# Transformer layer with latent attention and a gated feed-forward network

A Trainium2 kernel in raw Bass, and a series of changes to it. Each change is traced through the code, then its result is given.

The kernel runs one transformer layer over 16 batches of 512 rows, and `schedule` has every engine call `steps(a, f, p)`, which handles the attention of batch `a`, the feed-forward of batch `f` and the projections of batch `p` together. Two calls fill this three-stage pipeline, a `Fori` runs its steady part, and two calls drain it. `sp` issues the DMAs, `pe` does matmuls and transposes into the eight banks of `ps`, `act` copies and applies Exp, Silu and Gelu, `dve` does norms, rotations and reductions, and `pool` does the power and part of the bf16 split. Several buffers share bytes, for example `xt` lies in the first two rows of `hid_a` and `probs` lies in `hid_b`. Only counting semaphores order the engines, with waits whose counts grow with the batch number.

## The inputs

The reference program's inputs, by name, type and shape:

~~~text
L0_attn_x: float32 [16, 512, 256]
L0_attn_wq: float32 [256, 256]
L0_attn_w_down: float32 [256, 128]
L0_attn_wk_up: float32 [128, 256]
L0_attn_wv_up: float32 [128, 256]
L0_attn_wo: float32 [256, 256]
L0_ffn_w1_w: float32 [1024, 256]
L0_ffn_w1_s: float32 [1024]
L0_ffn_w2_w: float32 [1024, 256]
L0_ffn_w2_s: float32 [1024]
L0_ffn_h1_w: float32 [1024, 1024]
L0_ffn_h1_s: float32 [1024]
L0_ffn_h2_w: float32 [1024, 1024]
L0_ffn_h2_s: float32 [1024]
L0_ffn_w3_w: float32 [256, 1024]
L0_ffn_w3_s: float32 [256]
~~~

## The kernel

This version passes the check below.

~~~python
from contextlib import ExitStack
import numpy as np
import concourse.bass as bass
from concourse import mybir
F32 = mybir.dt.float32
BF16 = mybir.dt.bfloat16
ALU = mybir.AluOpType
ACT = mybir.ActivationFunctionType
AX = mybir.AxisListType
P = 128
B, T, E = 16, 512, 256
L = E // 2
H, D = 16, 16
F = 1024
PAGE = 64
TT = T // P
KE = E // P
KF = F // P
HG = 4
NG = H // HG
VW = D + 1
COL = 32
EPS = 1e-5
SCALE = float(D) ** -0.5
MASKED = -1e30
ROWS_QK = 7 * D
ROW_MASK = ROWS_QK
ROW_MAX = ROW_MASK + TT
Q_STACK = ((0, 0, 1), (0, 1, 1), (0, 2, 1), (1, 3, 1), (1, 4, 1), (1, 5, 1), (2, 6, 1))
K_STACK = ((0, 0, 3), (0, 3, 3), (0, 6, 1))
STACKS = 16 * (len(Q_STACK) + len(K_STACK))
WEIGHT_LOADS = 11
LN = TT + 7
STEPS = NG * TT
def program(nc, x, wq, wd, wk, wv, wo, w1, s1, w2, s2, h1, sh1, h2, sh2, w3, s3,
            cos, sin, qconst, kconst, ident, identb, out):
    scratch = nc.dram_tensor("qk_parts", [2, 3, 2, P, T], BF16).ap()
    max_scratch = nc.dram_tensor("max_parts", [3 * H, T], BF16).ap()
    with ExitStack() as ctx:
        def sb(name, shape, dt=F32):
            return ctx.enter_context(nc.sbuf_tensor(name, shape, dt))
        def sem(name):
            return ctx.enter_context(nc.semaphore(name))
        w1_sb, w2_sb = sb("w1_sb", [P, KE, F]), sb("w2_sb", [P, KE, F])
        h1_sb, h2_sb = sb("h1_sb", [P, KF, F]), sb("h2_sb", [P, KF, F])
        w3_sb = sb("w3_sb", [P, KF, E])
        wq_sb, wo_sb = sb("wq_sb", [P, KE, E]), sb("wo_sb", [P, KE, E])
        wd_sb = sb("wd_sb", [P, KE, L])
        wk_sb, wv_sb = sb("wk_sb", [P, E]), sb("wv_sb", [P, E])
        cos_sb, sin_sb = sb("cos_sb", [P, T]), sb("sin_sb", [P, T])
        s_sb = sb("s_sb", [P, 4, KF])
        s3_sb = sb("s3_sb", [P, E])
        id_sb, idb_sb = sb("id_sb", [P, P]), sb("idb_sb", [P, P], BF16)
        half = sb("half", [P, TT])
        qs, ks = sb("qs", [P, H, T], BF16), sb("ks", [P, H, T], BF16)
        v_sb = sb("v_sb", [P, TT, H, VW])
        rot = sb("rot", [P, 2, 2, T])
        parts = sb("parts", [P, 2, 3, T], BF16)
        mx, mr = sb("mx", [P, TT, H]), sb("mr", [P, TT, H])
        ms = sb("ms", [P, TT, 8, H], BF16)
        rsum = sb("rsum", [P, TT, HG])
        on = sb("on", [P, TT, E])
        x1n, x1o = sb("x1n", [P, TT, E]), sb("x1o", [P, TT, E])
        turned = sb("turned", [P, KE, T])
        hid_a, hid_b = sb("hid_a", [P, KF, T]), sb("hid_b", [P, KF, T])
        probs = hid_b[:, :, :].rearrange("p (s h) t -> p s h t", s=2)
        tmp = sb("tmp", [P, 2, T])
        xt = hid_a[:, 0:TT * E // T, :].rearrange("p a (b e) -> p (a b) e", e=E)
        og = rot[:, 1, 1, :]
        mt = parts[0:3 * H, 0, 0, :]
        xnT = rot[:, 0, :, :]
        latT = rot[:, 1, 0, :]
        stage = tmp[:, :, :].rearrange("p a (b e) -> p (a b) e", e=E)
        st = [sb(f"st{n}", [P, TT, 6]) for n in range(4)]
        mv = [sb(f"mv{n}", [P, 3, TT]) for n in range(4)]
        rs = [sb(f"rs{n}", [P, TT]) for n in range(4)]
        ps = ctx.enter_context(nc.psum_tensor("ps", [P, 8, T], F32))
        ps_mt = ps[:, 4, :].bitcast(BF16)[:, 0:T]
        weights_in, wffn_in, const_in, pool_const = (sem(n) for n in
                                                     ("weights_in", "wffn_in", "const_in", "pool_const"))
        sums_clear, max_out = sem("sums_clear"), sem("max_out")
        scratch_in = [sem(f"scratch_in{n}") for n in range(2)]
        x_in, xr_in, stack_in, mrow_in, out_done = (
            sem(n) for n in ("x_in", "xr_in", "stack_in", "mrow_in", "out_done"))
        stats = [sem(f"stats{n}") for n in range(4)]
        rstd = [sem(f"rstd{n}") for n in range(4)]
        xn_ready, x1_kept, x1_part, x1_ready, xn2_ready, y_done, out_ready = (
            sem(n) for n in ("xn_ready", "x1_kept", "x1_part", "x1_ready", "xn2_ready", "y_done", "out_ready"))
        xT_ps, lat_ps, qk_ps, v_ps, xT_sb, lat_sb, v_sbs = (
            sem(n) for n in ("xT_ps", "lat_ps", "qk_ps", "v_ps", "xT_sb", "lat_sb", "v_sbs"))
        terms, rotated, high_done, rest_done, mid_done, parts_ready = (
            sem(n) for n in ("terms", "rotated", "high_done", "rest_done", "mid_done", "parts_ready"))
        mx_ps, mx_used, msplit, mT_ps, mT_sb = (
            sem(n) for n in ("mx_ps", "mx_used", "msplit", "mT_ps", "mT_sb"))
        st_ps, exp_done, av_done, o_sb, o_ps, r_done, on_done = (
            sem(n) for n in ("st_ps", "exp_done", "av_done", "o_sb", "o_ps", "r_done", "on_done"))
        onT_ps, onT_sb, wo_ps, x2T_ps, x2T_sb = (
            sem(n) for n in ("onT_ps", "onT_sb", "wo_ps", "x2T_ps", "x2T_sb"))
        l1_ps, silu_done, g1_done, l2_ps, g2_done, l3_ps, g3_done, w3_ps, w3_used = (
            sem(n) for n in ("l1_ps", "silu_done", "g1_done", "l2_ps", "g2_done", "l3_ps", "g3_done",
                             "w3_ps", "w3_used"))
        def schedule(eng, steps):
            steps(None, None, 0)
            steps(0, None, 1)
            with eng.Fori(1, B - 1) as i:
                steps(i, i - 1, i + 1)
            steps(B - 1, B - 2, None)
            steps(None, B - 1, None)
        def later(b):
            return not (isinstance(b, int) and b == 0)
        block = ctx.enter_context(nc.Block())
        @block.sync
        def _(sp):
            def load_weights():
                for dst, src in ((wq_sb, wq), (wd_sb, wd), (wo_sb, wo)):
                    sp.dma_start(dst[:], src.rearrange("(k p) n -> p k n", p=P)).then_inc(weights_in, 16)
                for dst, src in ((wk_sb, wk), (wv_sb, wv), (cos_sb, cos), (sin_sb, sin)):
                    sp.dma_start(dst[:], src).then_inc(weights_in, 16)
                for dst, src in ((qs, qconst), (ks, kconst)):
                    sp.dma_start(dst[ROWS_QK:P, :, :],
                                 src.unsqueeze(1).to_broadcast([P - ROWS_QK, H, T])).then_inc(weights_in, 16)
                for dst, src in ((id_sb, ident), (idb_sb, identb)):
                    sp.dma_start(dst[:], src).then_inc(weights_in, 16)
                for n, s in enumerate((s1, s2, sh1, sh2)):
                    sp.dma_start(s_sb[:, n, :], s).then_inc(wffn_in, 16)
                sp.dma_start(s3_sb[:], s3.to_broadcast([P, E])).then_inc(wffn_in, 16)
                for dst, src in ((w1_sb, w1), (w2_sb, w2), (h1_sb, h1), (h2_sb, h2), (w3_sb, w3)):
                    sp.dma_start(dst[:], src.rearrange("(k p) n -> p k n", p=P)).then_inc(wffn_in, 16)
            def batch(dram, b):
                return dram[bass.ds(b, 1)].rearrange("a (t p) e -> p (a t) e", p=P)
            def load_x(b, f):
                if f is not None:
                    sp.wait_ge(w3_ps, TT * f)
                elif later(b):
                    sp.wait_ge(xT_ps, b)
                sp.dma_start(xt, batch(x, b)).then_inc(x_in, 16)
            def reload_x(b):
                if later(b):
                    sp.wait_ge(x1_kept, b)
                sp.dma_start(x1n[:], batch(x, b)).then_inc(xr_in, 16)
            def stacks(b):
                for n in range(4):
                    if n == 0 and later(b):
                        sp.wait_ge(stack_in, STACKS * b)
                    sp.wait_ge(parts_ready, 4 * b + n + 1)
                    sp.dma_start(scratch[n // 2, :, n % 2].rearrange("c p t -> p c t"),
                                 parts[:, n % 2]).then_inc(scratch_in[n % 2], 16)
                    if n % 2:
                        if n == 1 and later(b):
                            sp.wait_ge(av_done, STEPS * b)
                        for half_ in range(2):
                            sp.wait_ge(scratch_in[half_], 32 * b + 8 * (n + 1))
                        rows = scratch[n // 2].rearrange("c a (d h) t -> (c a d) (h t)", h=H)
                        for at, to, k in Q_STACK if n == 1 else K_STACK:
                            dst = (qs, ks)[n // 2][to * D:(to + k) * D].rearrange("p h t -> p (h t)")
                            sp.dma_start(dst, rows[at * D:(at + k) * D]).then_inc(stack_in, 16)
            def max_rows(b):
                sp.wait_ge(mT_sb, b + 1)
                sp.dma_start(max_scratch, mt).then_inc(max_out, 16)
                sp.wait_ge(max_out, 16 * (b + 1))
                sp.dma_start(qs[ROW_MAX:ROW_MAX + 3].rearrange("p h t -> p (h t)"),
                             max_scratch.rearrange("(r h) t -> r (h t)", h=H)).then_inc(mrow_in, 16)
            def store(b):
                sp.wait_ge(out_ready, b + 1)
                sp.dma_start(batch(out, b), stage).then_inc(out_done, 16)
            def steps(a, f, p):
                if p is not None:
                    load_x(p, f)
                    if not later(p):
                        load_weights()
                if a is not None:
                    reload_x(a)
                if p is not None:
                    stacks(p)
                    max_rows(p)
                if f is not None:
                    store(f)
            schedule(sp, steps)
            sp.wait_ge(out_done, 16 * B)
        @block.gpsimd
        def _(pool):
            def inverse_deviation(n, b):
                pool.wait_ge(stats[n], LN * (b + 1))
                nc.gpsimd.tensor_tensor(rs[n][:], mv[n][:, 2, :], half[:], ALU.pow).then_inc(rstd[n], 1)
            def split_rest(b, n):
                s = n % 2
                pool.wait_ge(high_done, 4 * b + n + 1)
                nc.gpsimd.tensor_tensor(rot[:, s, 1, :], rot[:, s, 0, :], parts[:, s, 0, :],
                                        ALU.subtract).then_inc(rest_done, 1)
                pool.wait_ge(rest_done, 4 * b + n + 1)
                pool.wait_ge(mid_done, 4 * b + n + 1)
                nc.gpsimd.tensor_tensor(parts[:, s, 2, :], rot[:, s, 1, :], parts[:, s, 1, :],
                                        ALU.subtract).then_inc(parts_ready, 1)
            def steps(a, f, p):
                if p is not None:
                    inverse_deviation(0, p)
                if p is not None:
                    for n in range(4):
                        split_rest(p, n)
                if a is not None:
                    inverse_deviation(1, a)
                    inverse_deviation(2, a)
                if f is not None:
                    inverse_deviation(3, f)
            nc.gpsimd.memset(half[:], -0.5).then_inc(pool_const, 1)
            nc.gpsimd.memset(v_sb[:], 1.0).then_inc(pool_const, 1)
            pool.wait_ge(pool_const, 1)
            schedule(pool, steps)
        @block.scalar
        def _(act):
            def evac_xT(b):
                act.wait_ge(xT_ps, b + 1)
                if later(b):
                    act.wait_ge(parts_ready, 4 * b)
                nc.scalar.copy(xnT, ps[:, 6:8, :]).then_inc(xT_sb, 1)
            def evac_lat(b):
                act.wait_ge(lat_ps, b + 1)
                nc.scalar.copy(latT, ps[:, 2, :]).then_inc(lat_sb, 1)
            def evac_v(b):
                act.wait_ge(v_ps, b + 1)
                if not later(b):
                    act.wait_ge(pool_const, 2)
                nc.scalar.copy(v_sb[:, :, :, 0:D],
                               ps[:, 0:2, :].rearrange("p a (b h d) -> p (a b) h d", b=2, d=D)).then_inc(v_sbs, 1)
            def split_high(b, n):
                s = n % 2
                act.wait_ge(rotated, 4 * b + n + 1)
                if n >= 2 or later(b):
                    act.wait_ge(scratch_in[s], 32 * b + 16 * (n // 2))
                nc.scalar.copy(parts[:, s, 0, :], rot[:, s, 0, :]).then_inc(high_done, 1)
                act.wait_ge(rest_done, 4 * b + n + 1)
                nc.scalar.copy(parts[:, s, 1, :], rot[:, s, 1, :]).then_inc(mid_done, 1)
            def keep_x1(b):
                act.wait_ge(x1_ready, b + 1)
                if later(b):
                    act.wait_ge(out_ready, b)
                nc.scalar.copy(x1o[:], x1n[:]).then_inc(x1_kept, 1)
            def exps(b):
                for u in range(2 * STEPS):
                    g, k = u // 2, u // 2 % TT
                    n = T - P * k
                    act.wait_ge(st_ps, 2 * STEPS * b + u + 1)
                    if g >= 2:
                        act.wait_ge(av_done, STEPS * b + g - 1)
                    elif later(b):
                        act.wait_ge(av_done, STEPS * b + g - 1)
                    two = slice(2 * (u % 2), 2 * (u % 2) + 2)
                    nc.scalar.activation(probs[:, g % 2, two, 0:n], ps[:, two, 0:n], ACT.Exp,
                                         scale=SCALE).then_inc(exp_done, 1)
            def evac_onT(b):
                act.wait_ge(onT_ps, b + 1)
                nc.scalar.copy(turned[:], ps[:, 4:6, :]).then_inc(onT_sb, 1)
            def evac_x2T(b):
                act.wait_ge(x2T_ps, b + 1)
                nc.scalar.copy(turned[:], ps[:, 4:6, :]).then_inc(x2T_sb, 1)
            def evac_mT(b):
                act.wait_ge(mT_ps, b + 1)
                if later(b):
                    act.wait_ge(mrow_in, 16 * b)
                nc.scalar.copy(mt, ps_mt[0:3 * H]).then_inc(mT_sb, 1)
            def silu(b, m):
                act.wait_ge(l1_ps, 8 * b + m + 1)
                if m < 2 and later(b):
                    act.wait_ge(out_done, 16 * b)
                elif m >= 2:
                    act.wait_ge(g1_done, 8 * b + m - 1)
                nc.scalar.activation(tmp[:, m % 2, :], ps[:, 2 * (m % 2), :], ACT.Silu,
                                     scale=s_sb[:, 0, m:m + 1]).then_inc(silu_done, 1)
            def gelu(b, m, ready, dst, n, done):
                act.wait_ge(ready, 8 * b + m + 1)
                nc.scalar.activation(dst[:, m, :], ps[:, m % 4, :], ACT.Gelu,
                                     scale=s_sb[:, n, m:m + 1]).then_inc(done, 1)
            def steps(a, f, p):
                if f is not None:
                    keep_x1(f)
                if a is not None:
                    exps(a)
                if p is not None:
                    evac_xT(p)
                    evac_lat(p)
                    evac_v(p)
                for m in range(KF):
                    if f is not None:
                        silu(f, m)
                    if p is not None and m % 2 == 1:
                        split_high(p, m // 2)
                if a is not None:
                    evac_onT(a)
                if f is not None:
                    for m in range(KF):
                        gelu(f, m, l2_ps, hid_b, 2, g2_done)
                if a is not None:
                    evac_x2T(a)
                if f is not None:
                    for m in range(KF):
                        gelu(f, m, l3_ps, hid_a, 3, g3_done)
                if p is not None:
                    evac_mT(p)
            act.wait_ge(wffn_in, 160)
            schedule(act, steps)
        @block.vector
        def _(dve):
            def mean_variance(n, b, tiles):
                for t in range(TT):
                    nc.vector.bn_stats(st[n][:, t, :], tiles(t)).then_inc(stats[n], 1)
                mean, square = st[n][:, :, 1::3], st[n][:, :, 2::3]
                dve.wait_ge(stats[n], LN * b + TT)
                nc.vector.tensor_tensor(mv[n][:, 0, :], mean[:, :, 0], mean[:, :, 1], ALU.add).then_inc(stats[n], 1)
                nc.vector.tensor_tensor(mv[n][:, 1, :], mean[:, :, 0], mean[:, :, 1], ALU.subtract).then_inc(stats[n], 1)
                nc.vector.tensor_tensor(mv[n][:, 2, :], square[:, :, 0], square[:, :, 1], ALU.add).then_inc(stats[n], 1)
                dve.wait_ge(stats[n], LN * b + TT + 3)
                nc.vector.tensor_scalar(mv[n][:, 0, :], mv[n][:, 0, :], 0.5, None, ALU.mult).then_inc(stats[n], 1)
                nc.vector.tensor_scalar(mv[n][:, 2, :], mv[n][:, 2, :], 1.0 / E, EPS, ALU.mult,
                                        ALU.add).then_inc(stats[n], 1)
                nc.vector.scalar_tensor_tensor(out=mv[n][:, 1, :], in0=mv[n][:, 1, :], scalar=0.25,
                                               in1=mv[n][:, 1, :], op0=ALU.mult, op1=ALU.mult).then_inc(stats[n], 1)
                dve.wait_ge(stats[n], LN * b + TT + 6)
                nc.vector.tensor_tensor(mv[n][:, 2, :], mv[n][:, 2, :], mv[n][:, 1, :], ALU.add).then_inc(stats[n], 1)
            def normalise(n, b, dst, tiles, done):
                dve.wait_ge(rstd[n], b + 1)
                for t in range(TT):
                    nc.vector.tensor_scalar(dst(t), tiles(t), mv[n][:, 0, t:t + 1], rs[n][:, t:t + 1],
                                            ALU.subtract, ALU.mult).then_inc(done, 1)
            def norm_x(b):
                dve.wait_ge(x_in, 16 * b + 16)
                mean_variance(0, b, lambda t: xt[:, t, :])
                normalise(0, b, lambda t: xt[:, t, :], lambda t: xt[:, t, :], xn_ready)
            def heads_out(b):
                for g in range(NG):
                    dve.wait_ge(av_done, STEPS * b + TT * (g + 1))
                    if g or later(b):
                        dve.wait_ge(o_ps, NG * b + g)
                    nc.vector.tensor_copy(og, ps[:, 4, :]).then_inc(o_sb, 1)
                    dve.wait_ge(o_ps, NG * b + g + 1)
                    if g or later(b):
                        dve.wait_ge(on_done, NG * b + g)
                    heads = ps[:, 5, :].rearrange("p (t h c) -> p t h c", t=TT, c=COL)
                    nc.vector.reciprocal(rsum[:], heads[:, :, :, D]).then_inc(r_done, 1)
                    dve.wait_ge(r_done, NG * b + g + 1)
                    if g == 0 and later(b):
                        dve.wait_ge(x2T_ps, b)
                    nc.vector.tensor_tensor(
                        on[:, :, g * HG * D:(g + 1) * HG * D].rearrange("p t (h d) -> p t h d", d=D),
                        heads[:, :, :, 0:D], rsum[:].unsqueeze(3).to_broadcast([P, TT, HG, D]),
                        ALU.mult).then_inc(on_done, 1)
            def rotate(b, n):
                s, bank = n % 2, 4 + 2 * (n // 2)
                dve.wait_ge(qk_ps, 2 * b + n // 2 + 1)
                if n == 0:
                    dve.wait_ge(v_ps, b + 1)
                if n >= 2:
                    dve.wait_ge(parts_ready, 4 * b + n - 1)
                first, second = ((cos_sb, sin_sb), (sin_sb, cos_sb))[n % 2]
                nc.vector.tensor_tensor(rot[:, s, 0, :], ps[:, bank, :], first[:], ALU.mult).then_inc(terms, 1)
                nc.vector.tensor_tensor(rot[:, s, 1, :], ps[:, bank + 1, :], second[:], ALU.mult).then_inc(terms, 1)
                dve.wait_ge(terms, 8 * b + 2 * n + 2)
                nc.vector.tensor_tensor(rot[:, s, 0, :], rot[:, s, 0, :], rot[:, s, 1, :],
                                        (ALU.subtract, ALU.add)[n % 2]).then_inc(rotated, 1)
            def gate(b, m):
                dve.wait_ge(silu_done, 8 * b + m + 1)
                nc.vector.scalar_tensor_tensor(out=hid_a[:, m, :], in0=ps[:, 2 * (m % 2) + 1, :],
                                               scalar=s_sb[:, 1, m:m + 1], in1=tmp[:, m % 2, :],
                                               op0=ALU.mult, op1=ALU.mult).then_inc(g1_done, 1)
            def attn_norms(b):
                dve.wait_ge(wo_ps, b + 1)
                proj = lambda t: ps[:, 6 + t // 2, (t % 2) * E:(t % 2 + 1) * E]
                mean_variance(1, b, proj)
                normalise(1, b, lambda t: on[:, t, :], proj, x1_part)
                dve.wait_ge(x1_part, TT * (b + 1))
                dve.wait_ge(xr_in, 16 * (b + 1))
                nc.vector.tensor_tensor(x1n[:], x1n[:], on[:], ALU.add).then_inc(x1_ready, 1)
                dve.wait_ge(x1_ready, b + 1)
                mean_variance(2, b, lambda t: x1n[:, t, :])
                normalise(2, b, lambda t: on[:, t, :], lambda t: x1n[:, t, :], xn2_ready)
            def head_max(b, h2, t):
                u = TT * h2 + t
                n = P * (t + 1)
                dve.wait_ge(mx_ps, 32 * b + u + 1)
                two = slice(4 + 2 * (u % 2), 6 + 2 * (u % 2))
                nc.vector.tensor_reduce(mx[:, t, 2 * h2:2 * h2 + 2], ps[:, two, 0:n], AX.X,
                                        ALU.max).then_inc(mx_used, 1)
            def split_max(b):
                dve.wait_ge(mx_used, 32 * (b + 1))
                nc.vector.tensor_scalar(ms[:, :, 0, :], mx[:], -1.0, None, ALU.mult).then_inc(msplit, 1)
                dve.wait_ge(msplit, 4 * b + 1)
                nc.vector.scalar_tensor_tensor(out=mr[:], in0=mx[:], scalar=-1.0, in1=ms[:, :, 0, :],
                                               op0=ALU.mult, op1=ALU.subtract).then_inc(msplit, 1)
                dve.wait_ge(msplit, 4 * b + 2)
                nc.vector.tensor_copy(ms[:, :, 1, :], mr[:]).then_inc(msplit, 1)
                dve.wait_ge(msplit, 4 * b + 3)
                nc.vector.tensor_tensor(ms[:, :, 2, :], mr[:], ms[:, :, 1, :], ALU.subtract).then_inc(msplit, 1)
            def ffn_norm(b):
                for t in range(TT):
                    dve.wait_ge(w3_ps, TT * b + t + 1)
                    nc.vector.tensor_tensor(stage[:, t, :], ps[:, t, 0:E], s3_sb[:], ALU.mult).then_inc(w3_used, 1)
                dve.wait_ge(w3_used, TT * (b + 1))
                mean_variance(3, b, lambda t: stage[:, t, :])
                normalise(3, b, lambda t: stage[:, t, :], lambda t: stage[:, t, :], y_done)
                dve.wait_ge(y_done, TT * (b + 1))
                dve.wait_ge(x1_kept, b + 1)
                nc.vector.tensor_tensor(stage, stage, x1o[:], ALU.add).then_inc(out_ready, 1)
            def steps(a, f, p):
                if p is not None:
                    norm_x(p)
                if a is not None:
                    heads_out(a)
                for m in range(KF):
                    if f is not None:
                        gate(f, m)
                    if p is not None and m % 2 == 1:
                        rotate(p, m // 2)
                if a is not None:
                    attn_norms(a)
                if p is not None:
                    for h2 in range(H // 2):
                        for t in range(TT):
                            head_max(p, h2, t)
                    split_max(p)
                if f is not None:
                    ffn_norm(f)
            nc.vector.memset(ps[:, 4, :], 0.0).then_inc(sums_clear, 1)
            nc.vector.memset(ms[:], 0.0).then_inc(sums_clear, 1)
            dve.wait_ge(sums_clear, 2)
            dve.wait_ge(weights_in, WEIGHT_LOADS * 16)
            dve.wait_ge(wffn_in, 160)
            schedule(dve, steps)
        @block.tensor
        def _(pe):
            def transposes(src, bank):
                for k in range(KE):
                    for t in range(TT):
                        last = nc.tensor.transpose(ps[:, bank + k, t * P:(t + 1) * P],
                                                   src[:, t, k * P:(k + 1) * P], id_sb[:])
                return last
            def project(b, a):
                pe.wait_ge(xn_ready, TT * (b + 1))
                transposes(xt, 6).then_inc(xT_ps, 1)
                pe.wait_ge(xT_sb, b + 1)
                for k in range(KE):
                    last = nc.tensor.matmul(ps[:, 2, :], wd_sb[:, k, :], xnT[:, k, :], start=(k == 0), stop=(k == KE - 1))
                last.then_inc(lat_ps, 1)
                if a is not None:
                    pe.wait_ge(on_done, NG * (a + 1))
                for half_ in range(2):
                    for k in range(KE):
                        last = nc.tensor.matmul(ps[:, 4 + half_, :], wq_sb[:, k, half_ * P:(half_ + 1) * P], xnT[:, k, :],
                                                start=(k == 0), stop=(k == KE - 1))
                last.then_inc(qk_ps, 1)
                pe.wait_ge(lat_sb, b + 1)
                for half_ in range(2):
                    last = nc.tensor.matmul(ps[:, 6 + half_, :], wk_sb[:, half_ * P:(half_ + 1) * P], latT,
                                            start=True, stop=True)
                last.then_inc(qk_ps, 1)
                for t in range(TT):
                    last = nc.tensor.matmul(ps[:, t // 2, (t % 2) * E:(t % 2 + 1) * E], latT[:, t * P:(t + 1) * P],
                                            wv_sb[:], start=True, stop=True)
                last.then_inc(v_ps, 1)
            def scores(b, gk):
                g, k = gk // TT, gk % TT
                n = T - P * k
                for two in range(2):
                    u = 2 * gk + two
                    if u >= 2 or later(b):
                        pe.wait_ge(exp_done, 2 * STEPS * b + u - 1)
                    for h in range(2):
                        head = g * HG + 2 * two + h
                        last = nc.tensor.matmul(ps[:, 2 * two + h, 0:n], ks[:, head, k * P:(k + 1) * P],
                                                qs[:, head, k * P:T], start=True, stop=True)
                    last.then_inc(st_ps, 1)
            def weigh(b, gk):
                g, k = gk // TT, gk % TT
                n = T - P * k
                pe.wait_ge(exp_done, 2 * (STEPS * b + gk + 1))
                if k == 0 and (g or later(b)):
                    pe.wait_ge(o_sb, NG * b + g)
                for h in range(HG):
                    last = nc.tensor.matmul(ps[h * COL:h * COL + VW, 4, k * P:T], v_sb[:, k, g * HG + h, :],
                                            probs[:, gk % 2, h, 0:n], start=(k == 0), stop=(k == TT - 1),
                                            skip_group_check=True)
                last.then_inc(av_done, 1)
            def turn_group(b, g):
                pe.wait_ge(o_sb, NG * b + g + 1)
                if g or later(b):
                    pe.wait_ge(on_done, NG * b + g)
                for t in range(TT):
                    last = nc.tensor.transpose(ps[:, 5, t * P:(t + 1) * P], og[:, t * P:(t + 1) * P], id_sb[:])
                last.then_inc(o_ps, 1)
            def attention(b, f_before):
                pe.wait_ge(stack_in, STACKS * (b + 1))
                pe.wait_ge(mrow_in, 16 * (b + 1))
                pe.wait_ge(v_sbs, b + 1)
                if f_before is not None:
                    pe.wait_ge(w3_used, TT * f_before)
                scores(b, 0)
                for gk in range(STEPS):
                    if gk + 1 < STEPS:
                        scores(b, gk + 1)
                    weigh(b, gk)
                    if gk % TT == 1 and gk > TT:
                        turn_group(b, gk // TT - 1)
                turn_group(b, NG - 1)
            def gated(b):
                pe.wait_ge(x2T_sb, b + 1)
                for m in range(KF):
                    if m >= 2:
                        pe.wait_ge(g1_done, 8 * b + m - 1)
                    for w, bank in ((w1_sb, 0), (w2_sb, 1)):
                        for k in range(KE):
                            last = nc.tensor.matmul(ps[:, 2 * (m % 2) + bank, :], w[:, k, m * P:(m + 1) * P],
                                                    turned[:, k, :], start=(k == 0), stop=(k == KE - 1))
                    last.then_inc(l1_ps, 1)
            def hidden(b, m, w, src, ready, own, done):
                pe.wait_ge(ready, 8 * (b + 1))
                if m >= 4:
                    pe.wait_ge(own, 8 * b + m - 3)
                for k in range(KF):
                    last = nc.tensor.matmul(ps[:, m % 4, :], w[:, k, m * P:(m + 1) * P], src[:, k, :],
                                            start=(k == 0), stop=(k == KF - 1))
                last.then_inc(done, 1)
            def output(b):
                pe.wait_ge(g3_done, 8 * (b + 1))
                for t in range(TT):
                    for k in range(KF):
                        last = nc.tensor.matmul(ps[:, t, 0:E], hid_a[:, k, t * P:(t + 1) * P], w3_sb[:, k, :],
                                                start=(k == 0), stop=(k == KF - 1))
                    last.then_inc(w3_ps, 1)
            def attn_out(b):
                pe.wait_ge(on_done, NG * (b + 1))
                transposes(on, 4).then_inc(onT_ps, 1)
                pe.wait_ge(onT_sb, b + 1)
                for t in range(TT):
                    for k in range(KE):
                        last = nc.tensor.matmul(ps[:, 6 + t // 2, (t % 2) * E:(t % 2 + 1) * E],
                                                turned[:, k, t * P:(t + 1) * P], wo_sb[:, k, :],
                                                start=(k == 0), stop=(k == KE - 1))
                last.then_inc(wo_ps, 1)
            def turn_x2(b):
                pe.wait_ge(xn2_ready, TT * (b + 1))
                transposes(on, 4).then_inc(x2T_ps, 1)
            def max_scores(b, h2):
                pe.wait_ge(stack_in, STACKS * (b + 1))
                for t in range(TT):
                    u = TT * h2 + t
                    n = P * (t + 1)
                    if u >= 2 or later(b):
                        pe.wait_ge(mx_used, 32 * b + u - 1)
                    for h in range(2):
                        head = 2 * h2 + h
                        last = nc.tensor.matmul(ps[:, 4 + 2 * (u % 2) + h, 0:n],
                                                qs[0:ROW_MAX, head, t * P:(t + 1) * P], ks[0:ROW_MAX, head, 0:n],
                                                start=True, stop=True)
                    last.then_inc(mx_ps, 1)
            def turn_max(b):
                pe.wait_ge(msplit, 4 * (b + 1))
                for t in range(TT):
                    last = nc.tensor.transpose(ps_mt[:, t * P:(t + 1) * P], ms[:, t].rearrange("p r h -> p (r h)"),
                                               idb_sb[:])
                last.then_inc(mT_ps, 1)
            def steps(a, f, p):
                if a is not None:
                    attention(a, f)
                if p is not None:
                    project(p, a)
                if f is not None:
                    if a is None:
                        pe.wait_ge(w3_used, TT * f)
                    else:
                        pe.wait_ge(exp_done, 2 * STEPS * (a + 1))
                    if p is not None:
                        pe.wait_ge(v_sbs, p + 1)
                        pe.wait_ge(lat_sb, p + 1)
                    gated(f)
                if a is not None:
                    if p is not None:
                        pe.wait_ge(terms, 8 * (p + 1))
                    attn_out(a)
                if f is not None:
                    for m in range(KF):
                        hidden(f, m, h1_sb, hid_a, g1_done, g2_done, l2_ps)
                if a is not None:
                    turn_x2(a)
                    pe.wait_ge(x2T_sb, a + 1)
                for m in range(KF):
                    if f is not None:
                        hidden(f, m, h2_sb, hid_b, g2_done, g3_done, l3_ps)
                    if p is not None:
                        if m == 0 and a is None:
                            pe.wait_ge(terms, 8 * (p + 1))
                        max_scores(p, m)
                if p is not None:
                    turn_max(p)
                    pe.wait_ge(mT_sb, p + 1)
                if f is not None:
                    output(f)
            pe.wait_ge(sums_clear, 1)
            pe.wait_ge(weights_in, WEIGHT_LOADS * 16)
            pe.wait_ge(wffn_in, 160)
            schedule(pe, steps)
def tables():
    inv = 1.0 / 10000.0 ** (np.arange(0, D, 2, dtype=np.float32) / D)
    ang = np.outer(np.arange(T, dtype=np.float32), inv)
    cos, sin = (np.repeat(f(ang).astype(np.float32).T, H, axis=0) for f in (np.cos, np.sin))
    tile, page = np.arange(T) // P, np.arange(T) // PAGE % 2
    q, k = np.zeros((2, P - ROWS_QK, T), np.float32)
    for t in range(TT):
        q[t] = MASKED * ((tile == t) & (page == 0))
        k[t] = (tile == t) & (page == 1)
    k[TT:TT + 3] = 1.0
    return cos, sin, q, k
def kernel(L0_attn_x, L0_attn_wq, L0_attn_w_down, L0_attn_wk_up, L0_attn_wv_up, L0_attn_wo,
           L0_ffn_w1_w, L0_ffn_w1_s, L0_ffn_w2_w, L0_ffn_w2_s, L0_ffn_h1_w, L0_ffn_h1_s,
           L0_ffn_h2_w, L0_ffn_h2_s, L0_ffn_w3_w, L0_ffn_w3_s):
    import ml_dtypes
    import concourse.bacc as bacc
    from concourse.bass_utils import run_bass_kernel_spmd
    cols = np.arange(E).reshape(H, D // 2, 2).transpose(2, 1, 0).reshape(E)
    cos, sin, qconst, kconst = tables()
    per_tile = lambda s: np.asarray(s).reshape(KF, P).T
    data = dict(
        x=L0_attn_x, wq=np.asarray(L0_attn_wq)[:, cols], wd=L0_attn_w_down,
        wk=np.asarray(L0_attn_wk_up)[:, cols], wv=L0_attn_wv_up, wo=L0_attn_wo,
        w1=np.asarray(L0_ffn_w1_w).T, s1=per_tile(L0_ffn_w1_s), w2=np.asarray(L0_ffn_w2_w).T,
        s2=per_tile(L0_ffn_w2_s), h1=np.asarray(L0_ffn_h1_w).T, sh1=per_tile(L0_ffn_h1_s),
        h2=np.asarray(L0_ffn_h2_w).T, sh2=per_tile(L0_ffn_h2_s), w3=np.asarray(L0_ffn_w3_w).T,
        s3=np.asarray(L0_ffn_w3_s).reshape(1, E), cos=cos, sin=sin,
        qconst=qconst.astype(ml_dtypes.bfloat16), kconst=kconst.astype(ml_dtypes.bfloat16),
        ident=np.eye(P, dtype=np.float32), identb=np.eye(P, dtype=ml_dtypes.bfloat16))
    nc = bacc.Bacc("TRN2", target_bir_lowering=False, num_devices=1)
    arrays = {f"in_{n}": np.ascontiguousarray(a) for n, a in data.items()}
    args = [nc.dram_tensor(n, a.shape, mybir.dt.from_np(a.dtype), kind="ExternalInput").ap()
            for n, a in arrays.items()]
    args.append(nc.dram_tensor("out", (B, T, E), F32, kind="ExternalOutput").ap())
    program(nc, *args)
    return run_bass_kernel_spmd(nc, [arrays], core_ids=[0]).results[0]["out"]
~~~

## The check

Each version is built for the chip and then run in the instruction-level simulator with its race detector on. The run must end, and the outputs must be finite and agree with the reference within bounds. A version can fail by a data race (a PSUM bank conflict among them), a semaphore race, a deadlock, NaN or inf, wrong values, a read of memory that it has not written, or a refusal by the build. The simulator fills memory that was never written with NaN and refuses most reads of bytes that still belong to an earlier tile.

## Change 1, to the kernel above

~~~diff
--- before.py
+++ after.py
@@ -102,7 +102,8 @@
         def schedule(eng, steps):
             steps(None, None, 0)
             steps(0, None, 1)
-            with eng.Fori(1, B - 1) as i:
+            steps(1, 0, 2)
+            with eng.Fori(2, B - 1) as i:
                 steps(i, i - 1, i + 1)
             steps(B - 1, B - 2, None)
             steps(None, B - 1, None)
@@ -129,7 +130,7 @@
             def batch(dram, b):
                 return dram[bass.ds(b, 1)].rearrange("a (t p) e -> p (a t) e", p=P)
             def load_x(b, f):
-                if f is not None:
+                if f is not None and later(f):
                     sp.wait_ge(w3_ps, TT * f)
                 elif later(b):
                     sp.wait_ge(xT_ps, b)
@@ -489,7 +490,7 @@
                 pe.wait_ge(stack_in, STACKS * (b + 1))
                 pe.wait_ge(mrow_in, 16 * (b + 1))
                 pe.wait_ge(v_sbs, b + 1)
-                if f_before is not None:
+                if f_before is not None and later(f_before):
                     pe.wait_ge(w3_used, TT * f_before)
                 scores(b, 0)
                 for gk in range(STEPS):
~~~

The change runs `steps(1, 0, 2)` ahead of the `Fori`, which now starts at 2, and gives `load_x` and `attention` a `later(...)` test that bypasses their `w3_ps` and `w3_used` waits at batch 0. Two things are to be checked: whether the load of batch 2 into `xt` is ordered after every earlier access of `hid_a`, and whether `scores(1, 0)` finds its `ps` banks free without the `w3_used` wait.

In the peeled call `load_x(2, 0)`, `f` is the integer 0, so `later(f)` is false and `elif later(b)` emits a wait for `xT_ps` at 2. `xt` is rows 0 and 1 of `hid_a`, touched so far by two loads, `norm_x` and `transposes(xt, 6)` of batches 0 and 1. The second `xT_ps` increment sits on the last transpose of batch 1, behind `xn_ready` at 8, and the Trainium skill's page "PSUM — Partial Sum Buffer" states that matmuls complete in program order. The first feed-forward write, `gate(0, 0)`, stands behind `norm_x(2)` and its wait for `x_in` at 48. The load is ordered on both sides.

`scores(1, 0)` writes banks 0 to 3. `weigh(0, 15)` already made `pe` wait for `exp_done` at 32, all of `exps(0)`. `project(1, 0)` waited for `lat_sb` at 2, which frees bank 2, and `attention` waits for `v_sbs` at 2, which frees banks 0 and 1. The first `output` ends this same step, so the bypassed `w3_used` count, 4 * 0, covered no read.

Verdict: it passes the check.

Result: the version passed the check.

## Change 2, to the kernel above

~~~diff
--- before.py
+++ after.py
@@ -108,6 +108,8 @@
             steps(None, B - 1, None)
         def later(b):
             return not (isinstance(b, int) and b == 0)
+        def stand_alone(eng):
+            eng.wait_ge(pool_const, 1)
         block = ctx.enter_context(nc.Block())
         @block.sync
         def _(sp):
@@ -131,12 +133,12 @@
             def load_x(b, f):
                 if f is not None:
                     sp.wait_ge(w3_ps, TT * f)
-                elif later(b):
-                    sp.wait_ge(xT_ps, b)
+                    stand_alone(sp)
                 sp.dma_start(xt, batch(x, b)).then_inc(x_in, 16)
             def reload_x(b):
                 if later(b):
                     sp.wait_ge(x1_kept, b)
+                    stand_alone(sp)
                 sp.dma_start(x1n[:], batch(x, b)).then_inc(xr_in, 16)
             def stacks(b):
                 for n in range(4):
~~~

The change removes the `xT_ps` wait from `load_x` and adds a wait for `pool_const` at 1, through `stand_alone`, in `load_x` and `reload_x`. Two things are to be checked: whether the load of batch 1 into `xt` is ordered after `transposes(xt, 6)` of batch 0, and whether `pool_const` reaches 1 without depending on anything that `sp` issues after its first `stand_alone` wait.

`load_x(1, None)` now issues its DMA with no wait of its own. Ahead of it on `sp` stands `stacks(0)`, which waits for `parts_ready` at 1. That increment needs `high_done`, which needs `rotated`, which needs `qk_ps` at 1. The matmuls behind `qk_ps` follow `pe.wait_ge(xT_sb, b + 1)`, and `evac_xT(0)` gives `xT_sb` only after `xT_ps` at 1, the increment on the last of the eight transposes. The Trainium skill's page "TensorE: Matmul & The Clock Gate" states that matmuls complete in program order, so all eight have read `xt`. The in-place `norm_x(0)` is older still, through `xn_ready` at 4.

`pool_const` is raised by the two memsets of `half` and `v_sb`, the first instructions of `pool`, with no wait ahead of them. Nothing lowers it, so it reaches 2 and stays there. The first `stand_alone` wait comes in the first `Fori` pass, since `reload_x(0)` skips its branch. It depends on nothing from `sp`, and the `w3_ps` and `x1_kept` waits still precede their DMAs.

Verdict: it passes the check.

Result: the version passed the check.

## Change 3, on top of change 1

~~~diff
--- before.py
+++ after.py
@@ -102,8 +102,7 @@
         def schedule(eng, steps):
             steps(None, None, 0)
             steps(0, None, 1)
-            steps(1, 0, 2)
-            with eng.Fori(2, B - 1) as i:
+            with eng.Fori(1, B - 1) as i:
                 steps(i, i - 1, i + 1)
             steps(B - 1, B - 2, None)
             steps(None, B - 1, None)
~~~

The change removes the separate `steps(1, 0, 2)` call and starts the `Fori` at 1 again, keeping the `later(...)` tests in `load_x` and `attention`. Two things are to be checked: whether `later` is true for the loop's `i - 1`, so that the `w3_ps` and `w3_used` waits are emitted, and whether those waits hold the right counts on the pass where `i` is 1.

`later` returns `not (isinstance(b, int) and b == 0)`. Inside `with eng.Fori(1, B - 1) as i` the index is a run-time loop value, so `i - 1` is an expression and no Python integer. The test is true, and the body carries both `sp.wait_ge(w3_ps, TT * f)` and `pe.wait_ge(w3_used, TT * f_before)` on every pass.

On the pass where `i` is 1 both counts are 4 * 0 and are met at once. No `output` has been issued before that pass, so there is no feed-forward access to cover. The load of batch 2 follows `stacks(1)`, whose wait for `parts_ready` at 5 needs `rotated`, then `qk_ps` at 3, then `xT_sb` at 2, then `xT_ps` at 2, the end of the batch 1 transposes. `scores(1, 0)` writes banks 0 to 3 after `exp_done` at 32 in `weigh(0, 15)`, `lat_sb` at 2 in `project(1, 0)` and `v_sbs` at 2. On the next pass both counts are 4, the four increments of `output(0)` and of `ffn_norm(0)`.

Verdict: it passes the check.

Result: the version passed the check.

## Change 4, to the kernel above

~~~diff
--- before.py
+++ after.py
@@ -137,7 +137,7 @@
             def reload_x(b):
                 if later(b):
                     sp.wait_ge(x1_kept, b)
-                sp.dma_start(x1n[:], batch(x, b)).then_inc(xr_in, 16)
+                    sp.dma_start(x1n[:], batch(x, b)).then_inc(xr_in, 16)
             def stacks(b):
                 for n in range(4):
                     if n == 0 and later(b):
~~~

The change moves the DMA into `x1n` in `reload_x` under `if later(b)`, next to the `x1_kept` wait. Two things are to be checked: whether `xr_in` reaches `16 * (b + 1)` for each batch at which `attn_norms` waits on it, and whether `x1n` holds the rows of batch `b` when `attn_norms(b)` adds `on` to it.

`reload_x` holds the only DMA that increments `xr_in`. In `steps(0, None, 1)` its argument is the integer 0, so `later(b)` is false and nothing is issued. `attn_norms(0)` on `dve` waits for `xr_in` at 16 * (0 + 1) = 16, while the count is 0. The next increment would come from `reload_x` on the loop's first pass, behind `max_rows(1)` on `sp`.

`max_rows(1)` waits for `mT_sb` at 2. `evac_mT(1)` gives that after `mT_ps` at 2, from `turn_max(1)` on `pe`. In the `pe` stream `turn_x2(0)` stands before `max_scores(1, m)` and `turn_max(1)`, and it waits for `xn2_ready` at 4. Those four increments come from `normalise(2, ...)` in `attn_norms(0)`, after the `xr_in` wait. So `dve` waits on `sp`, `sp` on `act` and `pe`, and `pe` on `dve`.

The second fault is that `x1n` has never been written when `on` is to be added to it for batch 0. That add stands behind the same `xr_in` wait and is never reached, so the kernel stops in this circle.

Verdict: it deadlocks.

Result: the version deadlocked.

~~~text
DeadlockException: Deadlock detected!
simulate(): machine quiescent with 35 timeline(s) still parked — deadlock:
  core 0 I-1263: parked on SemWait { wait: SyncWait { sync_type: semaphore, id: 109, ant_name: Some("xr_in"), wait_mode: sem_ge_imm, wait_value: Some(16), wait_reg: None }, receive_overhead_ns: 7 }
  core 0 I-1265: parked on DeviceAcquire { device: Engine { engine: DVE, component: WAIT_STAGE }, role: OTHER, parts: DeviceParts { mask: 65535, mode: 0 } }
  core 0 I-1266: parked on DeviceAcquire { device: Engine { engine: DVE, component: WAIT_STAGE }, role: OTHER, parts: DeviceParts { mask: 65535, mode: 0 } }
  core 0 I-1267: parked on DeviceAcquire { device: Engine { engine: DVE, component: WAIT_STAGE }, role: OTHER, parts: DeviceParts { mask: 65535, mode: 0 } }
[cut]
~~~

## Change 5, on top of change 1

~~~diff
--- before.py
+++ after.py
@@ -130,7 +130,7 @@
             def batch(dram, b):
                 return dram[bass.ds(b, 1)].rearrange("a (t p) e -> p (a t) e", p=P)
             def load_x(b, f):
-                if f is not None and later(f):
+                if f is not None:
                     sp.wait_ge(w3_ps, TT * f)
                 elif later(b):
                     sp.wait_ge(xT_ps, b)
~~~

The change drops the `later(f)` test in `load_x`, so the peeled `steps(1, 0, 2)` waits for `w3_ps` at 0 in place of `xT_ps` at 2. Two things are to be checked: whether the load of batch 2 into `xt` is ordered after `transposes(xt, 6)` of batch 1, and whether a `w3_ps` wait with the constant 0 is accepted and lets `sp` proceed.

The peeled `load_x(2, 0)` follows the whole of `steps(0, None, 1)` on `sp`, including `stacks(1)` with its wait for `parts_ready` at 5. That fifth increment needs `high_done` at 5, then `rotated` at 5, then `qk_ps` at 3. The matmuls behind `qk_ps` follow `pe.wait_ge(xT_sb, b + 1)` at 2, and `evac_xT(1)` raises `xT_sb` only after `xT_ps` at 2, the increment on the last transpose of batch 1. By the Trainium skill's page "TensorE: Matmul & The Clock Gate" matmuls complete in program order, so all eight transposes have read `xt`. The `norm_x(1)` writes came before them, through `xn_ready` at 8. The batch 2 load therefore finds `xt` free.

The emitted wait is for `w3_ps` at 4 * 0 = 0. Its first increment comes from `output(0)`, the last `pe` work of this same step, so the count is still 0. The comparison is greater-or-equal, so 0 is met at once and `sp` goes on. In the first loop pass `load_x` waits at 4, exactly the four increments of `output(0)`.

Verdict: it passes the check.

Result: the version passed the check.
